# Reordering the start-up phase of a fused cross-attention and MoE kernel across the five engine streams: weight, context and x loads, the Wq transpose and centring, first-batch keys and scores, and a few pipeline slots

A Trainium2 kernel in raw Bass, reviewed for correctness before it was run.

## The reference

~~~python
import numpy as np
import jax
import jax.numpy as jnp
def _softmax(x, axis=-1):
    return jax.nn.softmax(x, axis=axis)
def _gelu(x):
    return jax.nn.gelu(x, approximate=True)
def _silu(x):
    return jax.nn.silu(x)
def _sigmoid(x):
    return jax.nn.sigmoid(x)
def _layernorm(x, axis=-1, eps=1e-05):
    m = jnp.mean(x, axis=axis, keepdims=True)
    v = jnp.var(x, axis=axis, keepdims=True)
    return (x - m) / jnp.sqrt(v + eps)
def _scatter_add(tgt, idx, src, axis=0):
    return tgt.at[idx].add(src)
def _segment_sum(src, seg, n):
    return jax.ops.segment_sum(src, seg, n)
kernel_name = 'mk_xattn_ffn_d1_seqx_r4_6feb5a'
def setup_inputs(seed: int=0):
    np.random.seed(seed)
    _w = jnp.asarray
    def _rec_inputs():
        import jax
        import jax.numpy as jnp
        _rk = jax.random.key(seed)
        x = -0.0003929 + 0.9999 * jax.random.normal(jax.random.fold_in(_rk, 1), (4, 1024, 256), jnp.float32)
        _lenS = 1024 - jax.random.randint(jax.random.fold_in(_rk, 7), (4,), 0, max(1, 1024 // 4) + 1, jnp.int32)
        _lenS2 = 154 - jax.random.randint(jax.random.fold_in(_rk, 8), (4,), 0, max(1, 154 // 4) + 1, jnp.int32)
        _ctx_1024P = jax.random.normal(jax.random.fold_in(_rk, 11), (4, 16, 256), jnp.float32)
        _ctx_1024c = jax.random.dirichlet(jax.random.fold_in(_rk, 511), 0.3 * jnp.ones((16,), jnp.float32), (4, 154))
        _ctx_1024t = jnp.einsum('bsk,bkd->bsd', _ctx_1024c, _ctx_1024P)
        _ctx_1024t = _ctx_1024t * jax.lax.rsqrt(jnp.mean(jnp.square(_ctx_1024t)) + 1e-12) * 0.953939
        ctx_1024 = 2.81802e-05 + 1.00001 * (_ctx_1024t + 0.3 * jax.random.normal(jax.random.fold_in(_rk, 611), (4, 154, 256), jnp.float32))
        _validS = jnp.arange(1024)[None, :] < _lenS[:, None]
        _validS2 = jnp.arange(154)[None, :] < _lenS2[:, None]
        _causal = jnp.tril(jnp.ones((1024, 1024), dtype=bool))
        mask_SxS2_bk0 = jnp.logical_not(jnp.broadcast_to(_validS2[0:1, :], (1024, 154)))
        return (x, ctx_1024, mask_SxS2_bk0)
    x, ctx_1024, mask_SxS2_bk0 = _rec_inputs()
    def _L0_xattn_setup():
        import jax, jax.numpy as jnp
        import numpy as np
        B, S, D = (8, 512, 256)
        key = jax.random.key(seed)
        ks = jax.random.split(key, 9)
        scale = 1.0 / np.sqrt(D)
        inp = {'query': jax.random.normal(ks[0], (B, S, D), dtype=jnp.float32), 'key': jax.random.normal(ks[1], (B, S, D), dtype=jnp.float32), 'value': jax.random.normal(ks[2], (B, S, D), dtype=jnp.float32), 'mask': jnp.tril(jnp.ones((S, S), dtype=bool)), 'Wq': jax.random.normal(ks[3], (D, D), dtype=jnp.float32) * scale, 'bq': jax.random.normal(ks[4], (D,), dtype=jnp.float32) * 0.02, 'Wk': jax.random.normal(ks[5], (D, D), dtype=jnp.float32) * scale, 'bk': jax.random.normal(ks[6], (D,), dtype=jnp.float32) * 0.02, 'Wv': jax.random.normal(ks[7], (D, D), dtype=jnp.float32) * scale, 'bv': jax.random.normal(ks[8], (D,), dtype=jnp.float32) * 0.02}
        return inp
    _L0_xattn_all = _L0_xattn_setup()
    _L0_xattn_in = {k: v for k, v in _L0_xattn_all.items() if k in ('Wq', 'bq', 'Wk', 'bk', 'Wv', 'bv')}
    del _L0_xattn_all
    def _L0_ffn_setup():
        import jax, jax.numpy as jnp
        import numpy as np
        B, L, D = (4, 256, 256)
        E, H, K = (16, 128, 8)
        EPS = 1e-12
        def _l2norm(v, axis=-1):
            n = jnp.sqrt(jnp.sum(v * v, axis=axis, keepdims=True))
            return v / jnp.maximum(n, EPS)
        if __name__ == '__main__':
            out = reference(**setup_inputs())
            print(out.shape)
        key = jax.random.key(seed)
        ks = jax.random.split(key, 8)
        s = lambda fan_in: 1.0 / np.sqrt(fan_in)
        return {'x': jax.random.normal(ks[0], (B, L, D), jnp.float32), 'gate_w': jax.random.normal(ks[1], (E, D), jnp.float32) * s(D), 'w_gate': jax.random.normal(ks[2], (E, D, H), jnp.float32) * s(D), 'w_up': jax.random.normal(ks[3], (E, D, H), jnp.float32) * s(D), 'w_down': jax.random.normal(ks[4], (E, H, D), jnp.float32) * s(H), 'sw_gate': jax.random.normal(ks[5], (D, H), jnp.float32) * s(D), 'sw_up': jax.random.normal(ks[6], (D, H), jnp.float32) * s(D), 'sw_down': jax.random.normal(ks[7], (H, D), jnp.float32) * s(H)}
    _L0_ffn_all = _L0_ffn_setup()
    _L0_ffn_in = {k: v for k, v in _L0_ffn_all.items() if k in ('gate_w', 'w_gate', 'w_up', 'w_down', 'sw_gate', 'sw_up', 'sw_down')}
    del _L0_ffn_all
    return {'x': x, 'ctx_1024': ctx_1024, 'mask_SxS2_bk0': mask_SxS2_bk0, 'L0_xattn_Wq': _L0_xattn_in['Wq'], 'L0_xattn_bq': _L0_xattn_in['bq'], 'L0_xattn_Wk': _L0_xattn_in['Wk'], 'L0_xattn_bk': _L0_xattn_in['bk'], 'L0_xattn_Wv': _L0_xattn_in['Wv'], 'L0_xattn_bv': _L0_xattn_in['bv'], 'L0_ffn_gate_w': _L0_ffn_in['gate_w'], 'L0_ffn_w_gate': _L0_ffn_in['w_gate'], 'L0_ffn_w_up': _L0_ffn_in['w_up'], 'L0_ffn_w_down': _L0_ffn_in['w_down'], 'L0_ffn_sw_gate': _L0_ffn_in['sw_gate'], 'L0_ffn_sw_up': _L0_ffn_in['sw_up'], 'L0_ffn_sw_down': _L0_ffn_in['sw_down']}
def reference(x, ctx_1024, mask_SxS2_bk0, L0_xattn_Wq, L0_xattn_bq, L0_xattn_Wk, L0_xattn_bk, L0_xattn_Wv, L0_xattn_bv, L0_ffn_gate_w, L0_ffn_w_gate, L0_ffn_w_up, L0_ffn_w_down, L0_ffn_sw_gate, L0_ffn_sw_up, L0_ffn_sw_down):
    import jax
    import jax.numpy as jnp
    def _L0_xattn_ref(query, key, value, mask, Wq, bq, Wk, bk, Wv, bv):
        import jax, jax.numpy as jnp
        import numpy as np
        B, S, D = (8, 512, 256)
        dk = Wq.shape[1]
        q = jnp.einsum('bsd,de->bse', query, Wq) + bq
        k = jnp.einsum('bsd,de->bse', key, Wk) + bk
        v = jnp.einsum('bsd,de->bse', value, Wv) + bv
        scores = jnp.einsum('bqd,bkd->bqk', q, k) / jnp.sqrt(jnp.asarray(dk, q.dtype))
        scores = jnp.where(mask, scores, jnp.asarray(-jnp.inf, scores.dtype))
        attn = jax.nn.softmax(scores, axis=-1)
        return jnp.einsum('bqk,bkd->bqd', attn, v)
    def _L0_ffn_ref(x, gate_w, w_gate, w_up, w_down, sw_gate, sw_up, sw_down):
        import jax, jax.numpy as jnp
        import numpy as np
        B, L, D = (4, 256, 256)
        E, H, K = (16, 128, 8)
        EPS = 1e-12
        def _l2norm(v, axis=-1):
            n = jnp.sqrt(jnp.sum(v * v, axis=axis, keepdims=True))
            return v / jnp.maximum(n, EPS)
        if __name__ == '__main__':
            out = reference(**setup_inputs())
            print(out.shape)
        b, l, d = x.shape
        xf = x.reshape(-1, d)
        logits = _l2norm(xf) @ _l2norm(gate_w).T
        scores = jax.nn.sigmoid(logits)
        topk_scores, topk_idx = jax.lax.top_k(scores, K)
        topk_w = topk_scores / jnp.sum(topk_scores, axis=-1, keepdims=True)
        combine = jnp.sum(jax.nn.one_hot(topk_idx, E, dtype=xf.dtype) * topk_w[..., None], axis=1)
        g = jnp.einsum('nd,edh->neh', xf, w_gate)
        u = jnp.einsum('nd,edh->neh', xf, w_up)
        y = jnp.einsum('neh,ehd->ned', jax.nn.silu(g) * u, w_down)
        routed = jnp.einsum('ned,ne->nd', y, combine)
        shared = jax.nn.silu(xf @ sw_gate) * (xf @ sw_up) @ sw_down
        return (routed + shared).reshape(b, l, d)
    x = x + _L0_xattn_ref(_layernorm(x, axis=-1), ctx_1024, ctx_1024, mask_SxS2_bk0, L0_xattn_Wq, L0_xattn_bq, L0_xattn_Wk, L0_xattn_bk, L0_xattn_Wv, L0_xattn_bv)
    x = x + _L0_ffn_ref(_layernorm(x, axis=-1), L0_ffn_gate_w, L0_ffn_w_gate, L0_ffn_w_up, L0_ffn_w_down, L0_ffn_sw_gate, L0_ffn_sw_up, L0_ffn_sw_down)
    return x
_drawn_inputs = setup_inputs
def setup_inputs(seed=0):
    import zlib
    import numpy as np
    out = dict(_drawn_inputs(seed))
    spreads = {}
    factors = {'L0_xattn_bq': 5.549, 'L0_xattn_bk': 8.0}
    for name, (base, spread) in spreads.items():
        noise = np.random.default_rng([zlib.crc32(name.encode()), seed]).standard_normal(out[name].shape)
        drawn = base * np.exp(spread * noise) if base else spread * noise
        out[name] = jnp.asarray(drawn.astype(out[name].dtype))
    for name, factor in factors.items():
        out[name] = (out[name] * factor).astype(out[name].dtype)
    return out
~~~

## The kernel before

This version passed the check below.

Parts that the change does not touch are left out, as marked.

~~~python
from contextlib import ExitStack
import concourse.bass as bass
from concourse import mybir
ALU = mybir.AluOpType
ACT = mybir.ActivationFunctionType
AX_X = mybir.AxisListType.X
F32 = mybir.dt.float32
F32R = mybir.dt.float32r
U32 = mybir.dt.uint32
U8 = mybir.dt.uint8
P = 128
LN_EPS = 1e-5
NORM_EPS = 1e-12
MASKED = -3e38
HI, LO = 0, 1
PE_AT = dict(scores=(0, .5), attend=(5.5, 6), logits=(12,), turn_z=(12.5,), turn_c=(14.5,))
ACT_AT = dict(exps=(1.5, 2), probs_hi=(5,), t2_hi=(11.5,), read_z=(12.5,), tanh_scores=(13,), combine_rows=(15,))
DVE_AT = dict(maxes=(.5, 1.5), swap_p=(2.5,), sum_reciprocal=(3.5,), probs_lo=(5,), residual=(6, 6.5),
              ln2=(6.5, 7), ln2_scale=(8, 8.5), swap_x2=(8.5,), t2_lo=(11.5,), sum_logits=(13,), top_eight=(13.5,),
              weights=(13.5,))
POOL_AT = dict(ln2_std=(7.5, 7.5), inverse_norm=(8.5,))
DVE_SOON = dict(ln1=(10, 10.5), swap_x=(15.5,))
POOL_SOON = dict(add_bias=(12.5,), ln1_std=(11.5, 11.5))
POOL_FIRST = dict(ln1_std=(.5, .5))
WARM = 20
def xattn_moe_kernel(nc, x, ctx, mask, Wq, bq, Wk, bk, Wv, bv, gate_w, w_gate, w_up, w_down,
                     sw_gate, sw_up, sw_down, out):
    B, S, D = x.shape
    KEYS = ctx.shape[1]
    E, _, H = w_gate.shape
    TOK = 512
    TILES = TOK // P
    HALF = TOK // 2
    CHUNKS = B * S // TOK
    KD = D // P
    NE = E + 1
    TAIL = KEYS - P
    PAD = 32
    STACK = 3 * PAD
    KROW = P + PAD
    PAIRS = E // 2
    PLACES = 4
    WCOLS = 2 * KD * H + D
    UP0, DN0 = KD * H, 2 * KD * H
    SCALE = float(D) ** -0.5
    REST = (B - 1) * KEYS
    AHEAD = 3
    SQ = 32
    QUADS = P // SQ
    assert S == 2 * TOK and KD == 2 and H == P and 0 < TAIL < PAD and E % 4 == 0 and NE % 2 == 1 and B == 4
    assert REST <= 512 and 2 * E * TILES == P and B * PAD == P
    x_rows = x.rearrange("b s d -> (b s) d").rearrange("(c j p) d -> c p j d", p=P, j=TILES)
    c_rows = nc.dram_tensor("c_rows", [E, TOK], F32, kind="Internal").ap()
    p_rows = nc.dram_tensor("p_rows", [KROW, TOK], F32, kind="Internal").ap()
    t_rows = nc.dram_tensor("t_rows", [P, KD, TOK], F32, kind="Internal").ap()
    out_rows = out.rearrange("b s d -> (b s) d").rearrange("(c j p) d -> c p j d", p=P, j=TILES)
    with ExitStack() as stack:
        def sb(name, shape, dt=F32):
            return stack.enter_context(nc.sbuf_tensor(name, shape, dt))
        def sem(name):
            return stack.enter_context(nc.semaphore(name))
        W = sb("W", [P, NE, 2, WCOLS], F32R)
# ... lines 63 to 69 left out
        G = sb("G", [P, KD, 2 * E], F32R)
        hs = sb("hs", [P, 2, 2, TOK], F32R)
        A = sb("A", [P, B, KD, KEYS])
        brow = sb("brow", [P, B * KEYS])
        V = sb("V", [P, B, 2, D], F32R)
# ... lines 75 to 77 left out
        minus_half = sb("minus_half", [P, TILES])
        xin = sb("xin", [P, TILES, D])
        x2 = sb("x2", [P, 2, TILES, D])
        xn = sb("xn", [P, TILES, D])
# ... lines 82 to 97 left out
        STAGES = 3
# ... lines 99 to 115 left out
        KT = cb_flat[:, C1:C2].rearrange("p (k c) -> p k c", k=KD)
# ... lines 117 to 119 left out
        wv_in = x2[:, 1, KD:2 * KD, :]
        wq_in = x2[:, 0, KD:2 * KD, :]
        wq_sum = top8[:, 0, 0:2 * KD]
        wqT = hidden[:, 0, 1, :].rearrange("p (m d) -> p m d", m=KD)
        bq_rep = hidden[:, 1, 0, 0:KD * P].rearrange("p (k m) -> p k m", k=KD)
        ctxTt = hidden[:, 1, 1, 0:KD * B * PAD].rearrange("p (k c) -> p k c", k=KD)
        gw_n = zT[0:E, 0:D]
        mask_in = cT[:].bitcast(U8)[:, 0:S // P * KEYS].rearrange("p (t k) -> p t k", k=KEYS)
        def banks(name):
            return stack.enter_context(nc.psum_tensor(name, [P, 2, 512], F32))
        gate_ps, up_ps, y_ps, f_ps = (banks(n) for n in ("gate_ps", "up_ps", "y_ps", "f_ps"))
        (ctx0_loaded, ctx1_loaded, wk_loaded, wq_loaded, wv_loaded, bk_loaded, bq_loaded, gw_loaded, mask_loaded,
         bv_loaded, x_half, x_loaded, stored, c_stored, x_blocked, p_stored, p_moved, t_stored, t_moved) = (
            sem(n) for n in ("ctx0_loaded", "ctx1_loaded", "wk_loaded", "wq_loaded", "wv_loaded", "bk_loaded",
                             "bq_loaded", "gw_loaded", "mask_loaded", "bv_loaded", "x_half", "x_loaded", "stored", "c_stored",
                             "x_blocked", "p_stored", "p_moved", "t_stored", "t_moved"))
        cb_loaded = [sem(f"cb_loaded{i}") for i in range(PLACES)]
        staged = [sem(f"staged{i}") for i in range(STAGES)]
        (consts_set, tail_zeroed, ctx_turned, ctxT_read, wq_turned, wq_summed, wq_mean, wqT_read, kt_made, kt_read, a_made, a_read,
         bq_spread, brow_made, brow_scaled, v_made, v_hi, v_lo, vt_made, vt0_split, vt_split, vt_loaded, gate_summed, gate_inv, gate_scaled,
         gate_turned, gate_split, keep_set, pads_set, bias_first, w_hi, w_lo_dve, w_lo_pool) = (
# ... lines 141 to 157 left out
        FREE = 2
        POOL_SPLITS = (0, 1, 6, 8, 10, 12, 14, 16)
        EARLY = 5
# ... lines 161 to 178 left out
        def _(sp):
# ... lines 180 to 190 left out
            def load_x(c):
                sp.wait_ge(x2_made, upto(c - 1, 2, 2))
                sp.dma_start(xin[:], x_rows[c]).then_inc(x_loaded, 16)
            def load_x_blocks(c):
                if c > 1:
                    sp.wait_ge(t_moved, upto(c - 2, 16, 16))
# ... lines 197 to 235 left out
                        sp.wait_ge(v_made, B)
                sp.dma_start(cb[:, pair % PLACES].rearrange("p a t -> p (a t)"),
                             c_rows[2 * pair:2 * pair + 2, :].rearrange("a t -> (a t)").partition_broadcast(P)) \
                    .then_inc(cb_loaded[pair % PLACES], 16)
            def store(c):
                sp.wait_ge(y_added, upto(c, 2, 2 + FREE))
                sp.dma_start(out_rows[c], x2[:, c % 2]).then_inc(stored, 16)
            def store_last():
                for q in range(2):
                    sp.wait_ge(y_added, upto(CHUNKS - 1, 2, q + 1 + FREE))
                    sp.dma_start(out_rows[CHUNKS - 1, :, 2 * q:2 * q + 2, :], x2[:, 1, 2 * q:2 * q + 2, :]) \
                        .then_inc(stored, 16)
            def move_v_tails():
                sp.wait_ge(vt_split, 2)
                for row, part in ((0, HI), (PAD, HI), (2 * PAD, LO)):
                    for b in range(1, B):
                        sp.dma_start(Vtail[row:row + PAD, b, :].bitcast(F32),
                                     vt[b * PAD:(b + 1) * PAD, part, :].bitcast(F32)) \
                            .then_inc(vt_loaded, 16)
            sp.sem_inc(stored, 16 * FREE)
            sp.dma_start(ctx_main[:, 0, :], ctx[0, 0:P, :]).then_inc(ctx0_loaded, 16)
            sp.dma_start(xin[:, 0:2, :], x_rows[0][:, 0:2, :]).then_inc(x_half, 16)
            sp.wait_ge(tail_zeroed, 1)
            for b in range(B):
                sp.dma_start(ctx_tail[PAD * b:PAD * b + TAIL, :], ctx[b, P:KEYS, :]).then_inc(ctx0_loaded, 16)
            sp.dma_start(bk_col[:], bk.rearrange("(k p) -> p k", p=P), allow_slow_non_contiguous=True) \
                .then_inc(bk_loaded, 16)
            sp.dma_start(bq_col[:], bq.rearrange("(k p) -> p k", p=P), allow_slow_non_contiguous=True) \
                .then_inc(bq_loaded, 16)
            sp.dma_start(mask_in[:], mask.rearrange("(t p) k -> p t k", p=P)).then_inc(mask_loaded, 16)
            sp.dma_start(xin[:, 2:4, :], x_rows[0][:, 2:4, :]).then_inc(x_loaded, 16)
            sp.dma_start(ctx_main[:, 1:B, :], ctx[1:B, 0:P, :].rearrange("b p d -> p b d")).then_inc(ctx1_loaded, 16)
            sp.dma_start(bv_row[:], bv.partition_broadcast(1)).then_inc(bv_loaded, 16)
            sp.dma_start(wv_in, Wv.rearrange("(k p) e -> p k e", p=P)).then_inc(wv_loaded, 16)
            sp.dma_start(gw_in, gate_w).then_inc(gw_loaded, 16)
            for e in range(STAGES):
                load_stage(e)
            load_stage(STAGES)
            load_stage(STAGES + 1)
            load_x_blocks(1)
            move_v_tails()
            load_x(1)
            load_stage(STAGES + 2)
            spread(0, 0)
            spread(0, 1)
            load_stage(STAGES + 3)
            spread(0, 2)
            spread(0, 3)
            load_stage(EARLY + 2)
            load_stage(EARLY + 3)
            spread(0, PLACES)
            load_stage(EARLY + 4)
            load_stage(EARLY + 5)
            store_probs(1)
            load_stage(EARLY + 6)
            load_probs(1)
            spread(0, PLACES + 1)
            for e in range(EARLY + 7, NE):
                load_stage(e)
                if e % 2 == 1:
                    spread(0, PLACES + 2 + (e - EARLY - 8) // 2)
            assert PLACES + 2 + (NE - EARLY - 8) // 2 == PAIRS
            for c in range(CHUNKS):
# ... lines 299 to 310 left out
                if c + 2 < CHUNKS:
                    load_x_blocks(c + 2)
                if ahead:
                    for pair in range(PLACES):
# ... lines 315 to 319 left out
        def _(pe):
# ... lines 321 to 328 left out
            def keep_warm():
                pe.wait_ge(consts_set, 1)
                for _ in range(WARM):
                    turn(up_ps[:, 0, 0:P], ident[:], ident[:])
            def turn_ctx_first():
# ... lines 334 to 338 left out
                ins.then_inc(ctx_turned, 1)
            def turn_wq():
                pe.wait_ge(wq_loaded, 16)
                for m in range(KD):
                    for k in range(KD):
                        ins = turn(gate_ps[:, 0, m * D + k * P:m * D + (k + 1) * P], wq_in[:, k, m * P:(m + 1) * P],
                                   ident[:])
                ins.then_inc(wq_turned, 1)
            def turn_ctx_rest(k):
                if k == 0:
                    pe.wait_ge(ctx1_loaded, 16)
                else:
                    pe.wait_ge(wqT_read, 1)
                for b in range(1, B):
                    ins = turn((up_ps, gate_ps)[k][:, 0, (b - 1) * P:b * P], ctx_main[:, b, k * P:(k + 1) * P], ident[:])
                ins.then_inc(ctx_turned, 1)
            def keys_first():
# ... lines 356 to 371 left out
            def keys_by_wq_first():
                pe.wait_ge(wqT_read, 1)
                for k in range(KD):
                    for m in range(KD):
                        ins = mm(gate_ps[:, 1, k * KEYS:(k + 1) * KEYS], wqT[:, m, k * P:(k + 1) * P],
                                 KT[:, m, 0:KEYS], start=m == 0, stop=m == KD - 1)
                ins.then_inc(a_made, 1)
            def keys_by_wq_rest(k):
# ... lines 380 to 383 left out
                for m in range(KD):
                    ins = mm((gate_ps, y_ps)[k][:, 1, 0:REST], wqT[:, m, k * P:(k + 1) * P], KT[:, m, KEYS:B * KEYS],
                             start=m == 0, stop=m == KD - 1)
                ins.then_inc(a_made, 1)
            def bias_row_first():
                pe.wait_ge(bq_spread, 1)
                pe.wait_ge(kt_read, 2)
# ... lines 391 to 429 left out
            def turn_x_first(q):
                pe.wait_ge((x_half, x_loaded)[q], 16)
                turn_half(xin, t1_turned, q)
            def turn_ln2_first(q):
                pe.wait_ge(ln2_done, q + 1)
                turn_half(xn, t2_turned, q)
            def scores(c, q):
                if c == 0:
                    pe.wait_ge(t1_read, q + 1)
# ... lines 439 to 514 left out
            def gate(c, e):
                c, e = nxt(c, e)
                first_of(c, e, gate_ps, 0, silu_done, gate_done)
            def up(c, e):
                c, e = nxt(c, e)
# ... lines 520 to 530 left out
                    t = slice(j * P, (j + 1) * P)
                    ins = three_pass(y_ps[:, j // 2, (j % 2) * D:(j % 2 + 1) * D],
                                     [((hs[:, i, HI, t], hs[:, i, LO, t]),
                                       (W[:, e, HI, DN0:DN0 + D], W[:, e, LO, DN0:DN0 + D]))],
                                     first=e == 0 and j % 2 == 0, last=e == NE - 1 and j % 2 == 1)
                    if e == NE - 1 and j == 1:
                        ins.then_inc(y_half, 1)
                ins.then_inc(down_done, 1)
            def front(at, c):
                for part in due(PE_AT, "scores", at):
                    scores(c, part)
                for part in due(PE_AT, "attend", at):
                    attend(c, part)
                if due(PE_AT, "logits", at):
                    logits(c)
                if due(PE_AT, "turn_z", at):
                    turn_z(c)
                if due(PE_AT, "turn_c", at):
                    turn_c(c)
            pe.sem_inc(down_done, FREE)
            keep_warm()
            turn_ctx_first()
            turn_x_first(0)
            keys_first()
            turn_wq()
            bias_row_first()
            turn_x_first(1)
            keys_by_wq_first()
            turn_ctx_rest(0)
            turn_ctx_rest(1)
            scores(0, 0)
            scores(0, 1)
            value_tails()
            values(0, y_ps[:, 0, 0:D])
            turn_p_first(0)
            keys_rest(0)
            turn_p_first(1)
            keys_rest(1)
            attend(0, 0)
            attend(0, 1)
            values(1, y_ps[:, 0, 0:D])
            turn_router()
            bias_row_rest()
            keys_by_wq_rest(0)
            turn_ln2_first(0)
            turn_ln2_first(1)
            keys_by_wq_rest(1)
            logits(0)
            gate(0, 0)
            turn_z(0)
            up(0, 0)
            gate(0, 1)
            up(0, 1)
# ... lines 584 to 588 left out
            for c in range(CHUNKS):
                ahead = c + 1 < CHUNKS
                for s in range(NE):
                    if not ahead and s + AHEAD == NE - 1:
                        gate(c, NE - 1)
                        up(c, NE - 1)
                    down(c, s)
                    if ahead:
                        front(s, c + 1)
                    if (s + AHEAD < NE - 1 or ahead) and not (c == 0 and s == 1):
                        gate(c, s + AHEAD)
                        up(c, s + AHEAD)
                    if c == 0 and s == 0:
                        gate(c, s + AHEAD + 1)
                        up(c, s + AHEAD + 1)
                    if ahead:
                        front(s + .5, c + 1)
        @block.scalar
        def _(act):
            af = nc.scalar.activation
            def load_weights():
                act.dma_start(wk_in, Wk.rearrange("(k p) e -> p k e", p=P)).then_inc(wk_loaded, 16)
                act.dma_start(wq_in, Wq.rearrange("(k p) e -> p k e", p=P)).then_inc(wq_loaded, 16)
            def read_ctx_first():
                act.wait_ge(ctx_turned, 1)
                af(ctxT[:, :, 0, 0:P], y_ps[:, 0, 0:D].rearrange("p (k c) -> p k c", k=KD), ACT.Copy) \
                    .then_inc(ctxT_read, 1)
                af(ctxT[:, :, :, P:KROW], y_ps[:, 0, D:2 * D].rearrange("p (k b c) -> p k b c", k=KD, b=B), ACT.Copy) \
                    .then_inc(ctxT_read, 1)
            def read_ctx_tails():
                af(ctxTt, y_ps[:, 0, D:2 * D].rearrange("p (k c) -> p k c", k=KD), ACT.Copy).then_inc(ctxT_read, 1)
            def read_ctx_rest(k):
                act.wait_ge(ctx_turned, 2 + k)
                af(ctxT[:, k, 1:B, 0:P], (up_ps, gate_ps)[k][:, 0, 0:(B - 1) * P].rearrange("p (b c) -> p b c", c=P),
                   ACT.Copy).then_inc(ctxT_read, 1)
            def write_wqT():
                act.wait_ge(wq_turned, 1)
                act.wait_ge(wq_mean, 1)
                for m in range(KD):
                    ins = af(wqT[:, m, :], gate_ps[:, 0, m * D:(m + 1) * D], ACT.Identity, bias=wq_sum[:, KD + m:KD + m + 1])
                ins.then_inc(wqT_read, 1)
            def write_keep(t0, t1):
                act.wait_ge(mask_loaded, 16)
                act.wait_ge(consts_set, 2)
                af(keep[:, t0:t1, :], mask_in[:, t0:t1, :], ACT.Identity, scale=-MASKED, bias=masked[:, 0:1]) \
                    .then_inc(keep_set, 1)
            def read_keys_first():
                act.wait_ge(bk_loaded, 16)
                act.wait_ge(kt_made, 1)
                for m in range(KD):
                    af(KT[:, m, 0:KEYS], y_ps[:, 1, m * KEYS:(m + 1) * KEYS], ACT.Identity, bias=bk_col[:, m:m + 1]) \
                        .then_inc(kt_read, 1)
            def read_keys_rest(m):
                act.wait_ge(kt_made, 2 + m)
                af(KT[:, m, KEYS:B * KEYS], (y_ps, up_ps)[m][:, 1, 0:REST], ACT.Identity, bias=bk_col[:, m:m + 1]) \
                    .then_inc(kt_read, 1)
            def read_a_first():
                act.wait_ge(a_made, 1)
                af(A[:, 0, :, :], gate_ps[:, 1, 0:KD * KEYS].rearrange("p (k q) -> p k q", k=KD), ACT.Copy,
                   scale=SCALE).then_inc(a_read, 1)
            def read_a_rest(k):
                act.wait_ge(a_made, 2 + k)
                af(A[:, 1:B, k, :], (gate_ps, y_ps)[k][:, 1, 0:REST].rearrange("p (b q) -> p b q", q=KEYS), ACT.Copy,
                   scale=SCALE).then_inc(a_read, 1)
            def bias_row_first():
                act.wait_ge(brow_made, 1)
                af(brow[:, 0:KEYS], up_ps[:, 1, 0:KEYS], ACT.Copy, scale=SCALE).then_inc(brow_scaled, 1)
# ... lines 656 to 673 left out
            def router_hi():
                act.wait_ge(gate_turned, 1)
                af(G[:, :, 0:E], up_ps[:, 0, 0:KD * E].rearrange("p (k e) -> p k e", k=KD), ACT.Copy) \
                    .then_inc(gate_split, 1)
            def split_hi(e):
                act.wait_ge(staged[e % STAGES], 48 * (e // STAGES + 1))
                af(W[:, e, HI, :], stage[:, e % STAGES, :], ACT.Copy).then_inc(w_hi, 1)
            def read_t1_first(q):
                act.wait_ge(t1_turned, q + 1)
                af(xs[:, :, q * HALF:(q + 1) * HALF], f_ps[:, q, :].rearrange("p (k t) -> p k t", k=KD), ACT.Copy) \
# ... lines 684 to 688 left out
            def write_t2_hi(c):
                act.wait_ge(t_moved, upto(c - 1, 16, 16))
                for k in range(KD):
                    af(xT[:, c % 2, HI, k, :], tT[:, k, :], ACT.Copy).then_inc(t2_hi, 1)
            def exps(c, q):
                act.wait_ge(maxed, upto(c, 2, q + 1))
                for j in js(q):
                    af(att[:, j, 0:KEYS], att[:, j, 0:KEYS], ACT.Exp, bias=nmax[:, j:j + 1],
                       accum_out=att[:, j, KEYS:KEYS + 1]).then_inc(exped, 1)
            def probs_hi_first(q):
# ... lines 699 to 733 left out
            def tanh_gate(c, e):
# ... lines 735 to 738 left out
                if c == 0 and e == 1:
                    act.wait_ge(a_made, 3)
                af(ew[:, i, :], gate_ps[:, i, :], ACT.Tanh, scale=0.5).then_inc(tanh_done, 1)
            def hidden_hi(c, e):
                c, e = nxt(c, e)
                i = slot(c, e)
                act.wait_ge(h_done, upto(c, NE, e + 1 + FREE))
                act.wait_ge(down_done, upto(c, NE, e - 1 + FREE))
                af(hs[:, i, HI, :], h[:, i, :], ACT.Copy).then_inc(h_hi, 1)
            def front(at, c):
                for part in due(ACT_AT, "exps", at):
                    exps(c, part)
                if due(ACT_AT, "probs_hi", at):
                    write_probs_hi(c)
                if due(ACT_AT, "t2_hi", at):
                    write_t2_hi(c)
                if due(ACT_AT, "read_z", at):
                    read_z(c)
                if due(ACT_AT, "tanh_scores", at):
                    tanh_scores(c)
                if due(ACT_AT, "combine_rows", at):
                    combine_rows(c)
            act.sem_inc(h_hi, FREE)
            load_weights()
            read_ctx_first()
            read_t1_first(0)
            read_keys_first()
            write_keep(0, 2)
            write_wqT()
            read_ctx_tails()
            bias_row_first()
            router_norms()
            read_a_first()
            read_t1_first(1)
            write_keep(2, 4)
            read_ctx_rest(0)
            read_ctx_rest(1)
            split_hi(0)
            split_hi(1)
            exps(0, 0)
            exps(0, 1)
            vt_hi_first()
            write_v_hi(0, y_ps[:, 0, 0:D])
            probs_hi_first(0)
            probs_hi_first(1)
            write_vt_hi()
            read_keys_rest(0)
            read_keys_rest(1)
            split_hi(2)
            write_keep(4, 8)
            write_v_hi(1, y_ps[:, 0, 0:D])
            split_hi(3)
            bias_row_rest()
            router_hi()
            split_hi(4)
            t2_hi_first(0)
            t2_hi_first(1)
            read_a_rest(0)
            read_z(0)
            tanh_scores(0)
            tanh_gate(0, 0)
            read_a_rest(1)
            tanh_gate(0, 1)
            combine_rows(0)
            hidden_hi(0, 0)
            write_v_hi(2, f_ps[:, 0, 0:D])
            for c in range(CHUNKS):
                ahead = c + 1 < CHUNKS
                for s in range(NE):
# ... lines 808 to 815 left out
                    if c == 0 and s + EARLY < NE:
                        split_hi(s + EARLY)
                    if ahead:
                        front(s + .5, c + 1)
        @block.vector
        def _(dve):
            V_ = nc.vector
            def spread_bq():
                dve.wait_ge(bq_loaded, 16)
                dve.wait_ge(consts_set, 1)
                for m in range(KD):
                    ins = V_.tensor_scalar(bq_rep[:, m, :], ident[:], 0.0, bq_col[:, m:m + 1], ALU.mult, ALU.add)
                ins.then_inc(bq_spread, 1)
            def write_v_lo(b, ps):
                dve.wait_ge(v_hi, b + 1)
                V_.tensor_tensor(V[:, b, LO, :], ps, V[:, b, HI, :].bitcast(F32), ALU.subtract).then_inc(v_lo, 1)
            def mean_wq():
                dve.wait_ge(wq_turned, 1)
                V_.tensor_reduce(wq_sum[:, 0:KD], gate_ps[:, 0, :].rearrange("p (m d) -> p m d", m=KD), AX_X, ALU.add) \
                    .then_inc(wq_summed, 1)
                dve.wait_ge(wq_summed, 1)
                V_.tensor_scalar(wq_sum[:, KD:2 * KD], wq_sum[:, 0:KD], -1.0 / D, None, ALU.mult).then_inc(wq_mean, 1)
            def vt_lo_first():
                dve.wait_ge(vt0_split, 1)
                dve.wait_ge(v_hi, 1)
                V_.tensor_tensor(Vtail[2 * PAD:STACK, 0, :], y_ps[0:PAD, 0, D:2 * D], Vtail[0:PAD, 0, :].bitcast(F32),
                                 ALU.subtract).then_inc(vt0_split, 1)
            def write_vt_lo():
                dve.wait_ge(vt_split, 1)
                V_.tensor_tensor(vt[:, LO, :], y_ps[:, 0, D:2 * D], vt[:, HI, :].bitcast(F32), ALU.subtract) \
                    .then_inc(vt_split, 1)
            def router_scaled():
                dve.wait_ge(gate_inv, 1)
                V_.tensor_scalar(gw_n, gw_in, gsq[:, 2:3], None, ALU.mult).then_inc(gate_scaled, 1)
            def router_lo():
                dve.wait_ge(gate_split, 1)
                V_.tensor_tensor(G[:, :, E:2 * E], up_ps[:, 0, 0:KD * E].rearrange("p (k e) -> p k e", k=KD),
                                 G[:, :, 0:E].bitcast(F32), ALU.subtract).then_inc(gate_split, 1)
            def add_bias_first(q):
                dve.wait_ge(keep_set, q + 1)
                dve.wait_ge(brow_scaled, 1)
                V_.tensor_tensor(keepb[:, 2 * q:2 * q + 2, :], keep[:, 2 * q:2 * q + 2, :],
                                 brow[:, 0:KEYS].unsqueeze(1).broadcast_to([P, 2, KEYS]), ALU.add) \
                    .then_inc(bias_first, 1)
            def split_lo(e):
# ... lines 861 to 877 left out
            def ln1(c, q):
                if c == 0 and q == 0:
                    dve.wait_ge(x_half, 16)
                else:
                    dve.wait_ge(x_loaded, upto(c, 16, 16))
                if c > 0 and q == 0:
                    dve.wait_ge(inv_norms, upto(c - 1, 1, 1))
                ln_stats(xin, True, ln1_stats, c, q)
            def swap_x(c):
                dve.wait_ge(x_blocked, upto(c - 1, 64, 64))
                V_.transpose(xs[:].rearrange("p k t -> p (k t)"), blocks[:]).then_inc(x_swapped, 1)
            def swap_p(c):
                dve.wait_ge(exped, upto(c, TILES, TILES))
                V_.transpose(p_blocks, att[:].rearrange("t j (b r) -> t r j b", b=SQ)).then_inc(p_swapped, 1)
# ... lines 892 to 901 left out
            def write_t2_lo(c):
                for k in range(KD):
                    dve.wait_ge(t2_hi, upto(c, 2, k + 1))
                    V_.tensor_tensor(xT[:, c % 2, LO, k, :], tT[:, k, :], xT[:, c % 2, HI, k, :].bitcast(F32),
                                     ALU.subtract).then_inc(t2_lo, 1)
            def mask_and_max(c, q):
                if c == 0:
                    dve.wait_ge(bias_first, q + 1)
# ... lines 910 to 915 left out
                for j in js(q):
                    ins = V_.scalar_tensor_tensor(out=att[:, j, 0:KEYS], in0=f_ps[:, q, (j % 2) * KEYS:(j % 2 + 1) * KEYS],
                                                  scalar=rstd[:, j:j + 1], in1=keepb[:, j, :], op0=ALU.mult, op1=ALU.add)
                ins.then_inc(scaled, 1)
                dve.wait_ge(scaled, upto(c, 2, q + 1))
                V_.tensor_reduce(nmax[:, 2 * q:2 * q + 2], att[:, 2 * q:2 * q + 2, 0:KEYS], AX_X, ALU.max, negate=True) \
                    .then_inc(maxed, 1)
            def sum_reciprocal(c):
                dve.wait_ge(exped, upto(c, TILES, TILES))
                V_.reciprocal(rsum, esum).then_inc(rsummed, 1)
# ... lines 926 to 931 left out
            def probs_lo_first(q):
# ... lines 933 to 936 left out
                V_.tensor_tensor(ptail[PAD:2 * PAD, t], f_ps[0:PAD, q, HALF:2 * HALF],
                                 ptail[0:PAD, t].bitcast(F32), ALU.subtract).then_inc(p_lo, 1)
            def residual(c, q):
                if q == 0:
                    dve.wait_ge(rsummed, upto(c, 1, 1))
                    dve.wait_ge(stored, upto(c, 16, 16))
                dve.wait_ge(attended, upto(c, 2, q + 1))
                for j in js(q):
                    ins = V_.scalar_tensor_tensor(out=x2[:, c % 2, j, :], in0=f_ps[:, q, (j % 2) * D:(j % 2 + 1) * D],
                                                  scalar=rsum[:, j:j + 1], in1=xin[:, j, :],
                                                  op0=ALU.mult, op1=ALU.add)
                ins.then_inc(x2_made, 1)
            def ln2(c, q):
# ... lines 950 to 953 left out
            def sum_logits(c):
                dve.wait_ge(z_turned, upto(c, 1, 1))
                V_.tensor_reduce(z, f_ps[:, 0, 0:TILES * 2 * E].rearrange("p (j t e) -> p j e t", j=TILES, t=2),
                                 AX_X, ALU.add).then_inc(z_summed, 1)
            def top_eight(c):
                dve.wait_ge(tanh_z, upto(c, 1, 1))
                V_.tensor_scalar(score, z, 0.5, 0.5, ALU.mult, ALU.add).then_inc(scores_set, 1)
                dve.wait_ge(scores_set, upto(c, 1, 1))
                for j in range(TILES):
# ... lines 963 to 965 left out
                for j in range(TILES):
                    V_.match_replace(rest[:, j, :], top8[:, j, :], score[:, j, :], 0.0).then_inc(rest_set, 1)
                V_.tensor_reduce(ssum, top8[:], AX_X, ALU.add).then_inc(rest_set, 1)
            def weights(c):
                dve.wait_ge(rest_set, upto(c, TILES + 1, TILES + 1))
# ... lines 971 to 976 left out
            def silu_up(c, e):
                c, e = nxt(c, e)
                i = slot(c, e)
                dve.wait_ge(tanh_done, upto(c, NE, e + 1))
                V_.scalar_tensor_tensor(out=ew[:, i, :], in0=ew[:, i, :], scalar=1.0, in1=gate_ps[:, i, :],
                                        op0=ALU.add, op1=ALU.mult).then_inc(silu_done, 1)
                dve.wait_ge(silu_done, upto(c, NE, e + 1 + FREE))
                dve.wait_ge(up_done, upto(c, NE, e + 1))
# ... lines 985 to 991 left out
            def add_y(c):
                for q in range(2):
# ... lines 994 to 997 left out
                    v = x2[:, c % 2, 2 * q:2 * q + 2, :].rearrange("p j d -> p (j d)")
                    V_.tensor_tensor(v, v, y_ps[:, q, :], ALU.add).then_inc(y_added, 1)
            def front(at, c):
                if due(DVE_AT, "swap_p", at):
                    swap_p(c)
                for part in due(DVE_AT, "maxes", at):
                    mask_and_max(c, part)
                if due(DVE_AT, "sum_reciprocal", at):
                    sum_reciprocal(c)
                if due(DVE_AT, "probs_lo", at):
                    write_probs_lo(c)
                for part in due(DVE_AT, "residual", at):
                    residual(c, part)
                for part in due(DVE_AT, "ln2", at):
                    ln2(c, part)
                for part in due(DVE_AT, "ln2_scale", at):
                    ln2_scale(c, part)
                if due(DVE_AT, "swap_x2", at):
                    swap_x2(c)
                if due(DVE_AT, "t2_lo", at):
                    write_t2_lo(c)
                if due(DVE_AT, "sum_logits", at):
                    sum_logits(c)
                if due(DVE_AT, "top_eight", at):
                    top_eight(c)
                if due(DVE_AT, "weights", at):
                    weights(c)
            def soon(at, c):
                for part in due(DVE_SOON, "ln1", at):
                    ln1(c, part)
                if due(DVE_SOON, "swap_x", at):
                    swap_x(c)
            for s_ in (silu_done, prod_done, h_lo):
                dve.sem_inc(s_, FREE)
            dve.sem_inc(y_added, FREE)
            ln1(0, 0)
            spread_bq()
            mean_wq()
            ln1(0, 1)
            add_bias_first(0)
            add_bias_first(1)
            mask_and_max(0, 0)
            mask_and_max(0, 1)
            vt_lo_first()
            write_v_lo(0, y_ps[:, 0, 0:D])
            sum_reciprocal(0)
            probs_lo_first(0)
            probs_lo_first(1)
            write_vt_lo()
            router_scaled()
            residual(0, 0)
            ln2(0, 0)
            residual(0, 1)
            ln2(0, 1)
            ln2_scale(0, 0)
            ln2_scale(0, 1)
            router_lo()
            write_v_lo(1, y_ps[:, 0, 0:D])
            t2_lo_first(0)
            t2_lo_first(1)
            split_lo(2)
            split_lo(3)
            sum_logits(0)
# ... lines 1061 to 1091 left out
        def _(pool):
# ... lines 1093 to 1114 left out
            def inverse_std(stats_ready, done, first, c, q):
                pool.wait_ge(stats_ready, upto(c, 2, q + 1))
                j = slice(2 * q, 2 * q + 2)
                pg.tensor_scalar(var_eps[:, j], meanvar[:, j, 1], LN_EPS, 1.0, ALU.add, ALU.mult).then_inc(std_step, 1)
                pool.wait_ge(std_step, upto(c, 4, q + 1 if first else q + 3))
                pg.tensor_tensor(rstd[:, j], var_eps[:, j], minus_half[:, j], ALU.pow).then_inc(done, 1)
            def add_bias(c):
# ... lines 1122 to 1126 left out
                pg.tensor_tensor(keepb[:], keep[:, (c % 2) * TILES:(c % 2 + 1) * TILES, :],
                                 brow[:, c // 2 * KEYS:(c // 2 + 1) * KEYS].unsqueeze(1)
                                 .broadcast_to([P, TILES, KEYS]), ALU.add).then_inc(bias_added, 1)
            def ln1_std(c, q):
                inverse_std(ln1_stats, ln1_rstd, True, c, q)
            def ln2_std(c, q):
                inverse_std(ln2_stats, ln2_rstd, False, c, q)
            def inverse_norm(c):
                pool.wait_ge(ln2_rstd, upto(c, 2, 2))
                pg.tensor_tensor(rsq, rstd, rstd, ALU.mult).then_inc(norm_step, 1)
# ... lines 1137 to 1199 left out
_INS = ['x', 'ctx_1024', 'mask_SxS2_bk0', 'L0_xattn_Wq', 'L0_xattn_bq', 'L0_xattn_Wk', 'L0_xattn_bk',
        'L0_xattn_Wv', 'L0_xattn_bv', 'L0_ffn_gate_w', 'L0_ffn_w_gate', 'L0_ffn_w_up', 'L0_ffn_w_down',
        'L0_ffn_sw_gate', 'L0_ffn_sw_up', 'L0_ffn_sw_down']
def kernel(**inputs):
# ... lines 1204 to 1208 left out
    for name in _INS:
        a = _np.ascontiguousarray(inputs[name])
        arrays[f"in_{name}_dram"] = a
        args.append(nc.dram_tensor(f"in_{name}_dram", a.shape, mybir.dt.from_np(a.dtype), kind="ExternalInput").ap())
    out = nc.dram_tensor("out_0_dram", arrays["in_x_dram"].shape, F32, kind="ExternalOutput").ap()
# ... lines 1214 to 1217 left out
~~~

## The change

The change shortens the prologue before the first scores. Wq is loaded and transposed first, and its mean removal and write-back move from the Scalar engine to the Vector engine, so that the Scalar engine is free for context, keys and x. The first batch's scores then run ahead of the remaining context transposes, and the x loads, exponentials and weight splits are rearranged to match. Three smaller adjustments go with this: the probability swap runs half a step earlier, the second LN2 deviation runs one step later, and there are fewer warm-up transposes.

~~~diff
--- before.py
+++ after.py
@@ -14,16 +14,16 @@
 MASKED = -3e38
 HI, LO = 0, 1
 PE_AT = dict(scores=(0, .5), attend=(5.5, 6), logits=(12,), turn_z=(12.5,), turn_c=(14.5,))
 ACT_AT = dict(exps=(1.5, 2), probs_hi=(5,), t2_hi=(11.5,), read_z=(12.5,), tanh_scores=(13,), combine_rows=(15,))
-DVE_AT = dict(maxes=(.5, 1.5), swap_p=(2.5,), sum_reciprocal=(3.5,), probs_lo=(5,), residual=(6, 6.5),
+DVE_AT = dict(maxes=(.5, 1.5), swap_p=(2,), sum_reciprocal=(3.5,), probs_lo=(5,), residual=(6, 6.5),
               ln2=(6.5, 7), ln2_scale=(8, 8.5), swap_x2=(8.5,), t2_lo=(11.5,), sum_logits=(13,), top_eight=(13.5,),
               weights=(13.5,))
-POOL_AT = dict(ln2_std=(7.5, 7.5), inverse_norm=(8.5,))
+POOL_AT = dict(ln2_std=(7.5, 8.5), inverse_norm=(8.5,))
 DVE_SOON = dict(ln1=(10, 10.5), swap_x=(15.5,))
 POOL_SOON = dict(add_bias=(12.5,), ln1_std=(11.5, 11.5))
 POOL_FIRST = dict(ln1_std=(.5, .5))
-WARM = 20
+WARM = 17
 def xattn_moe_kernel(nc, x, ctx, mask, Wq, bq, Wk, bk, Wv, bv, gate_w, w_gate, w_up, w_down,
                      sw_gate, sw_up, sw_down, out):
     B, S, D = x.shape
     KEYS = ctx.shape[1]
@@ -253,27 +253,27 @@
                                      vt[b * PAD:(b + 1) * PAD, part, :].bitcast(F32)) \
                             .then_inc(vt_loaded, 16)
             sp.sem_inc(stored, 16 * FREE)
             sp.dma_start(ctx_main[:, 0, :], ctx[0, 0:P, :]).then_inc(ctx0_loaded, 16)
-            sp.dma_start(xin[:, 0:2, :], x_rows[0][:, 0:2, :]).then_inc(x_half, 16)
             sp.wait_ge(tail_zeroed, 1)
             for b in range(B):
                 sp.dma_start(ctx_tail[PAD * b:PAD * b + TAIL, :], ctx[b, P:KEYS, :]).then_inc(ctx0_loaded, 16)
+            sp.dma_start(xin[:, 0:2, :], x_rows[0][:, 0:2, :]).then_inc(x_half, 16)
+            sp.dma_start(xin[:, 2:4, :], x_rows[0][:, 2:4, :]).then_inc(x_loaded, 16)
             sp.dma_start(bk_col[:], bk.rearrange("(k p) -> p k", p=P), allow_slow_non_contiguous=True) \
                 .then_inc(bk_loaded, 16)
             sp.dma_start(bq_col[:], bq.rearrange("(k p) -> p k", p=P), allow_slow_non_contiguous=True) \
                 .then_inc(bq_loaded, 16)
             sp.dma_start(mask_in[:], mask.rearrange("(t p) k -> p t k", p=P)).then_inc(mask_loaded, 16)
-            sp.dma_start(xin[:, 2:4, :], x_rows[0][:, 2:4, :]).then_inc(x_loaded, 16)
             sp.dma_start(ctx_main[:, 1:B, :], ctx[1:B, 0:P, :].rearrange("b p d -> p b d")).then_inc(ctx1_loaded, 16)
             sp.dma_start(bv_row[:], bv.partition_broadcast(1)).then_inc(bv_loaded, 16)
             sp.dma_start(wv_in, Wv.rearrange("(k p) e -> p k e", p=P)).then_inc(wv_loaded, 16)
             sp.dma_start(gw_in, gate_w).then_inc(gw_loaded, 16)
             for e in range(STAGES):
                 load_stage(e)
             load_stage(STAGES)
+            load_x_blocks(1)
             load_stage(STAGES + 1)
-            load_x_blocks(1)
             move_v_tails()
             load_x(1)
             load_stage(STAGES + 2)
             spread(0, 0)
@@ -548,19 +548,19 @@
                 if due(PE_AT, "turn_c", at):
                     turn_c(c)
             pe.sem_inc(down_done, FREE)
             keep_warm()
+            turn_wq()
             turn_ctx_first()
             turn_x_first(0)
             keys_first()
-            turn_wq()
-            bias_row_first()
             turn_x_first(1)
             keys_by_wq_first()
+            bias_row_first()
+            scores(0, 0)
+            scores(0, 1)
             turn_ctx_rest(0)
             turn_ctx_rest(1)
-            scores(0, 0)
-            scores(0, 1)
             value_tails()
             values(0, y_ps[:, 0, 0:D])
             turn_p_first(0)
             keys_rest(0)
@@ -606,10 +606,10 @@
         @block.scalar
         def _(act):
             af = nc.scalar.activation
             def load_weights():
+                act.dma_start(wq_in, Wq.rearrange("(k p) e -> p k e", p=P)).then_inc(wq_loaded, 16)
                 act.dma_start(wk_in, Wk.rearrange("(k p) e -> p k e", p=P)).then_inc(wk_loaded, 16)
-                act.dma_start(wq_in, Wq.rearrange("(k p) e -> p k e", p=P)).then_inc(wq_loaded, 16)
             def read_ctx_first():
                 act.wait_ge(ctx_turned, 1)
                 af(ctxT[:, :, 0, 0:P], y_ps[:, 0, 0:D].rearrange("p (k c) -> p k c", k=KD), ACT.Copy) \
                     .then_inc(ctxT_read, 1)
@@ -620,14 +620,8 @@
             def read_ctx_rest(k):
                 act.wait_ge(ctx_turned, 2 + k)
                 af(ctxT[:, k, 1:B, 0:P], (up_ps, gate_ps)[k][:, 0, 0:(B - 1) * P].rearrange("p (b c) -> p b c", c=P),
                    ACT.Copy).then_inc(ctxT_read, 1)
-            def write_wqT():
-                act.wait_ge(wq_turned, 1)
-                act.wait_ge(wq_mean, 1)
-                for m in range(KD):
-                    ins = af(wqT[:, m, :], gate_ps[:, 0, m * D:(m + 1) * D], ACT.Identity, bias=wq_sum[:, KD + m:KD + m + 1])
-                ins.then_inc(wqT_read, 1)
             def write_keep(t0, t1):
                 act.wait_ge(mask_loaded, 16)
                 act.wait_ge(consts_set, 2)
                 af(keep[:, t0:t1, :], mask_in[:, t0:t1, :], ACT.Identity, scale=-MASKED, bias=masked[:, 0:1]) \
@@ -763,26 +757,25 @@
             read_ctx_first()
             read_t1_first(0)
             read_keys_first()
             write_keep(0, 2)
-            write_wqT()
+            read_t1_first(1)
+            read_a_first()
+            bias_row_first()
             read_ctx_tails()
-            bias_row_first()
             router_norms()
-            read_a_first()
-            read_t1_first(1)
             write_keep(2, 4)
+            split_hi(0)
+            exps(0, 0)
+            exps(0, 1)
             read_ctx_rest(0)
             read_ctx_rest(1)
-            split_hi(0)
-            split_hi(1)
-            exps(0, 0)
-            exps(0, 1)
             vt_hi_first()
             write_v_hi(0, y_ps[:, 0, 0:D])
             probs_hi_first(0)
             probs_hi_first(1)
             write_vt_hi()
+            split_hi(1)
             read_keys_rest(0)
             read_keys_rest(1)
             split_hi(2)
             write_keep(4, 8)
@@ -834,8 +827,14 @@
                 V_.tensor_reduce(wq_sum[:, 0:KD], gate_ps[:, 0, :].rearrange("p (m d) -> p m d", m=KD), AX_X, ALU.add) \
                     .then_inc(wq_summed, 1)
                 dve.wait_ge(wq_summed, 1)
                 V_.tensor_scalar(wq_sum[:, KD:2 * KD], wq_sum[:, 0:KD], -1.0 / D, None, ALU.mult).then_inc(wq_mean, 1)
+            def write_wqT():
+                dve.wait_ge(wq_mean, 1)
+                for m in range(KD):
+                    ins = V_.tensor_scalar(wqT[:, m, :], gate_ps[:, 0, m * D:(m + 1) * D], wq_sum[:, KD + m:KD + m + 1],
+                                           None, ALU.add)
+                ins.then_inc(wqT_read, 1)
             def vt_lo_first():
                 dve.wait_ge(vt0_split, 1)
                 dve.wait_ge(v_hi, 1)
                 V_.tensor_tensor(Vtail[2 * PAD:STACK, 0, :], y_ps[0:PAD, 0, D:2 * D], Vtail[0:PAD, 0, :].bitcast(F32),
@@ -1029,15 +1028,16 @@
                     swap_x(c)
             for s_ in (silu_done, prod_done, h_lo):
                 dve.sem_inc(s_, FREE)
             dve.sem_inc(y_added, FREE)
+            mean_wq()
+            write_wqT()
             ln1(0, 0)
             spread_bq()
-            mean_wq()
             ln1(0, 1)
             add_bias_first(0)
+            mask_and_max(0, 0)
             add_bias_first(1)
-            mask_and_max(0, 0)
             mask_and_max(0, 1)
             vt_lo_first()
             write_v_lo(0, y_ps[:, 0, 0:D])
             sum_reciprocal(0)
~~~

## The check

The check is the build for the chip, then a run in the instruction-level simulator with its race detector on. The run must end, and the outputs must be finite and agree with the reference within bounds. The ways it can end:

A. it passes
B. a data race: two accesses to the same memory (SBUF, PSUM or DRAM) that nothing orders, a PSUM bank conflict among them
C. a semaphore race: a wait that different increments can meet, or an increment or clear that is not ordered with a wait and can change what the wait sees
D. deadlock or hang: instructions wait on each other for ever, whether the build finds the cycle, the simulator stops, or the run times out
E. NaN or inf turns up in an output or on the way
F. wrong values: finite, but they differ from the reference by more than the check allows
G. a read of memory that was never written or still holds another tile's data, or an access out of bounds
H. the build refuses the kernel: no space, an operand or instruction that the hardware rules do not allow, or a check of the builder such as low-precision accumulation
I. the chip stops the program with an error

## The review, before the run

**Wq path.** `turn_wq` waits for `wq_loaded`, and `keep_warm` has already waited for the identity. DVE `mean_wq` waits for `wq_turned`, and the new `write_wqT` waits for `wq_mean`, reads `gate_ps[:, 0]` and raises `wqT_read`. `turn_ctx_rest(1)` overwrites that bank only after `wqT_read`. This is safe.

**First-batch KT.** This is the place that deserves the least trust.
- `read_keys_first` on ACT writes `KT[:, m, 0:KEYS]`. It first waits for `bk_loaded` and `kt_made`, then raises `kt_read` twice.
- PE reads the same bytes in `keys_by_wq_first`, whose only wait is `pe.wait_ge(wqT_read, 1)`.

Before the change, two things covered that read.
- `bias_row_first` ran earlier on PE and carries `pe.wait_ge(kt_read, 2)`.
- `wqT_read` came from ACT's `write_wqT`, which stood after `read_keys_first` in ACT's stream.

The change removes both. PE now runs `keys_first`, `turn_x_first(1)`, `keys_by_wq_first`, `bias_row_first`, so the `kt_read` wait comes after the read. `wqT_read` now comes from DVE, whose first work is `mean_wq()` and `write_wqT()`. That chain depends only on the Wq load and the PE transpose, never on ACT's write of `KT`.

The other PE waits do not help. `turn_x_first(1)` waits for `x_loaded`, a DMA issued behind `tail_zeroed` only. `keys_first` comes before the KT write, because it produces the PSUM that ACT reads. The body of `keys_by_wq_first` is unchanged and fully visible.

In time the two accesses are close. After `keys_first`, PE has four 128-column transposes left. ACT has two activations of 154 columns, at several hundred ns each, after waiting for the bk load that now queues behind both x halves. PE may read KT before it is written. In either order, nothing orders the ACT write and the PE read. The Trainium skill's architecture overview says engines run in parallel and synchronise only through semaphores.

**PSUM elsewhere.** `bias_row_first` uses `up_ps` bank 1 and `turn_ctx_rest(0)` uses bank 0. `scores(0, q)` waits for `t1_read` before reusing the `f_ps` bank. `keys_by_wq_first` writes `gate_ps` bank 1, away from DVE's reads of bank 0. No new conflict is visible.

**Start-up deadlock.** ACT waits for `t1_turned` 2, `a_made` 1 and `brow_made` 1, in PE's new order. DVE's `mask_and_max(0, 0)` needs `bias_first` 1 only. `add_bias_first(1)` needs `write_keep(2, 4)`, which ACT runs before `exps`. `read_ctx_rest` follows `exps`, while PE's `turn_ctx_rest` follows `scores`. No cycle.

**Semaphore counts.** `ctxT_read`, `keep_set`, `w_hi`, `bias_first` and `a_made` keep their numeric order. `x_loaded` still receives 16 for chunk 0.

**Loads.** `load_x_blocks(1)` now precedes `load_stage(STAGES + 1)`, so it no longer follows the second weight split. If `blocks` shared storage with `ctx_main`, that would be a second race. The allocation is left out, so this is a lesser doubt.

**Steady state.** `swap_p` at 2 waits for all exponentials of the chunk. ACT issues the last of them at 2, fed by `maxes` at 1.5. `ln2_std` part 1 at 8.5 shares a slot with `inverse_norm`, which waits for both `ln2_rstd` counts. This is safe if Pool's front issues `ln2_std` first, as its definitions and table do. `std_step` order is unchanged.

**Numerics.** `write_wqT` performs the same addition on another engine. `WARM` affects only timing.

The likely first report is the unordered ACT write and PE read of `KT`. NaN or an unwritten read are other faces of the same fault.

Chances: A 5%, B 77%, C 2%, D 4%, E 5%, F 1%, G 5%, H 1%, I 0%.

Forecast: B

## The result

The version failed with a data race.

~~~text
RaceCondition: Single-core race (core 0)
WRITE(cb) without proper synchronization with prior op READ(cb) which is PE instruction #40, but this WRITE is only synchronized with PE instructions through #33.
Prior Instruction I-541 :  PE Matmult out=[dt.float32@gate_ps_set+666:[[1024, 128], [1, 154]]] in=[dt.float32@cb_set+1536:[[4096, 128], [1, 154]], dt.float32@hidden_set+640:[[2048, 128], [1, 128]]] start_tensor_calc=True stop_tensor_calc=False tile_size=(128, 128) tile_position=(0, 0) 
Current Instruction I-4905 : ACT Activation wait:S[kt_made]>=1 out=[dt.float32@cb_set+1536:[[4096, 128], [1, 154]]] in=[dt.float32@y_ps_set+512:[[1024, 128], [1, 154]], dt.float32@bk_col_set:[[2, 128], [1, 1]], 1, 0] func=ActivationFunctionType.Identity  update:S[kt_read]++1
~~~

## The repair

A later version passed the same check. Against the failing version:

~~~diff
--- before.py
+++ after.py
@@ -365,18 +365,19 @@
                     pe.wait_ge(ctxT_read, 5)
                 else:
                     pe.wait_ge(brow_scaled, 1)
                 for k in range(KD):
                     ins = mm((y_ps, up_ps)[m][:, 1, 0:REST].rearrange("p (b c) -> p b c", c=KEYS),
                              wk_in[:, k, m * P:(m + 1) * P], ctxT[:, k, 1:B, 0:KEYS], start=k == 0, stop=k == KD - 1)
                 ins.then_inc(kt_made, 1)
             def keys_by_wq_first():
                 pe.wait_ge(wqT_read, 1)
+                pe.wait_ge(kt_read, 2)
                 for k in range(KD):
                     for m in range(KD):
                         ins = mm(gate_ps[:, 1, k * KEYS:(k + 1) * KEYS], wqT[:, m, k * P:(k + 1) * P],
                                  KT[:, m, 0:KEYS], start=m == 0, stop=m == KD - 1)
                 ins.then_inc(a_made, 1)
             def keys_by_wq_rest(k):
                 if k == 0:
                     pe.wait_ge(a_read, 1)
                 else:
~~~

## Why

**The fault.** `KT` is a view of `cb` (`KT = cb_flat[:, C1:C2]`). ACT writes its first-batch columns in `read_keys_first`, after `act.wait_ge(kt_made, 1)`. PE reads the same columns in `keys_by_wq_first`, through `KT[:, m, 0:KEYS]`. In the failing version the only wait inside `keys_by_wq_first` is `pe.wait_ge(wqT_read, 1)`.

Before the change two things ordered write and read, neither of them inside `keys_by_wq_first`:
- PE ran `bias_row_first` earlier, with its `pe.wait_ge(kt_read, 2)`.
- `wqT_read` was raised by ACT's `write_wqT`, which stood after `read_keys_first` in ACT's stream.

The change moved `bias_row_first` behind `keys_by_wq_first`, and moved `write_wqT` to DVE. DVE's chain to `wqT_read` is `wq_loaded`, `turn_wq`, `mean_wq`, `write_wqT`. It never passes through the `KT` write. `kt_read` is now awaited only after the read.

**The message.**
- The write goes to `cb_set+1536` with bias `bk_col_set` at offset 0, which is m = 0 of `read_keys_first`.
- The read is the matmul into `gate_ps_set+666`. That is 512 + 154, bank 1 with k = 1.
- Its weights are at `hidden_set+640`, which is 512 + 128: `wqT[:, 0, 128:256]`, so m = 0. This agrees with `start_tensor_calc=True`.

The two PE numbers fit a count of transposes and matmuls from 1, taking four transposes each for `turn_ctx_first` and `turn_x_first` and four matmuls for `keys_first`, whose bodies are not fully printed:

| PE step | instructions |
|---|---|
| `keep_warm` (`WARM = 17`) | 1–17 |
| `turn_wq` | 18–21 |
| `turn_ctx_first` | 22–25 |
| `turn_x_first(0)` | 26–29 |
| `keys_first` | 30–33 |
| `turn_x_first(1)` | 34–37 |
| `keys_by_wq_first` | 38–41 |

`kt_made` reaches 1 at #33, the end of `keys_first`, so the write is ordered only with PE "through #33". The matmul with k = 1, m = 0 is #40. The tool names the pair as a write after an unordered read. The dataflow that is broken is the reverse: the read needed the write's result.

**The repair.** One line is added, `pe.wait_ge(kt_read, 2)` in `keys_by_wq_first`. `read_keys_first` raises `kt_read` once per m, so a count of 2 means both halves of `KT` are written before PE reads them. This cures the fault, because it adds the true producer-to-consumer edge at the place of the read.

It adds no cycle. Before `read_keys_first`, ACT needs `turn_ctx_first`, `turn_x_first(0)`, `keys_first` and the bk load. The PE steps all stand before the new wait in PE's stream, and the load needs nothing from it.

The repair diff touches nothing else. The `WARM`, `swap_p`, `ln2_std` and load-order edits, and the move of `load_x_blocks(1)`, all stay in the version that passed, so none of them had to be undone for the check to pass.

**Not settled.** The report has the read as the earlier operation, but nothing shows which values PE received, or whether NaN would have followed.

## On a chip

Yes, it could: PE could form the first batch's `A` from `KT` bytes that ACT has not yet written, and the scores could then be wrong; nothing shown here says that the chip would report it. This rests on the code and on the Trainium skill's architecture overview, which says the engines run in parallel and synchronise only through semaphores. No chip run is shown.

## The review in hindsight

The review was right in letter and cause. The deciding step was to take the unchanged `keys_by_wq_first`, list its operands, and ask for each one which wait covers its writer. It found that `KT` had been covered only by `kt_read` in `bias_row_first` and by the place of `write_wqT` in ACT's stream, and that "The change removes both."

It also rightly put the race first, with NaN or an unwritten read behind it, since "In either order, nothing orders the ACT write and the PE read." Its timing estimate, that PE might reach `KT` early, agrees with the report, where the PE read is the prior operation and the ACT write the current one.

One doubt left open was whether moving `load_x_blocks(1)` ahead of `load_stage(STAGES + 1)` was a second race. The storage of `blocks` is not printed, so it could not be closed by reading. The repaired version keeps that move and passes.

## What to carry to other kernels

When an operation moves to another engine, its semaphore stops vouching for whatever the old engine did earlier in its stream, except for work that the new engine's own chain of waits passes through. For each waiter on that semaphore, list every operand it reads and find a wait that covers each operand's writer. Do the same when a block containing a wait is moved later on its engine, since blocks that used to follow it may have relied on that wait. A consumer that waits explicitly for each of its producers no longer leans on such order for the data it reads; later overwrites of that data, and cycles among the waits, still have to be checked.
